# A change to a kernel

A Trainium2 kernel in raw Bass. Each change is traced through the code before it is run; then its result is given, and at the end why.

## The inputs

The reference program's inputs, by name, type and shape:

~~~text
x: float32 [3125, 128]
src: int32 [103125]
dst: int32 [103125]
L0_gnn_Wl1: float32 [128, 128]
L0_gnn_bl1: float32 [128]
L0_gnn_Wr1: float32 [128, 128]
L0_gnn_Wl2: float32 [128, 128]
L0_gnn_bl2: float32 [128]
L0_gnn_Wr2: float32 [128, 128]
L1_gnn_W_self: float32 [128, 128]
L1_gnn_b_self: float32 [128]
L1_gnn_W_neigh: float32 [128, 128]
L1_gnn_b_neigh: float32 [128]
L2_gnn_W_neigh1: float32 [128, 128]
L2_gnn_W_self1: float32 [128, 128]
L2_gnn_b_self1: float32 [128]
L2_gnn_W_neigh2: float32 [128, 128]
L2_gnn_W_self2: float32 [128, 128]
L2_gnn_b_self2: float32 [128]
L2_gnn_W_neigh3: float32 [128, 128]
L2_gnn_W_self3: float32 [128, 128]
L2_gnn_b_self3: float32 [128]
L3_gnn_Wq: float32 [128, 128]
L3_gnn_bq: float32 [128]
L3_gnn_Wk: float32 [128, 128]
L3_gnn_bk: float32 [128]
L3_gnn_Wv: float32 [128, 128]
L3_gnn_bv: float32 [128]
L3_gnn_Wo: float32 [128, 128]
L3_gnn_bo: float32 [128]
L3_gnn_gamma1: float32 [128]
L3_gnn_beta1: float32 [128]
L3_gnn_gamma2: float32 [128]
L3_gnn_beta2: float32 [128]
~~~

## The kernel

This version passes the check below. Parts that the changes do not touch are left out, as marked.

~~~python
from contextlib import ExitStack
import concourse.bass as bass
from concourse import mybir
F32 = mybir.dt.float32
BF16 = mybir.dt.bfloat16
I32 = mybir.dt.int32
ALU = mybir.AluOpType
ACT = mybir.ActivationFunctionType
AX = mybir.AxisListType
ENG = mybir.EngineType
P = 128
N = 3125
E = 103125
D = 128
H = 8
DH = D // H
# ... lines 17 to 25 left out
GC = 4
GS = 6
GE = GC * GS * P
NG = -(-E // GE)
# ... lines 30 to 57 left out
class Num:
    def __init__(self, c, k=None, m=2):
        self.c, self.k, self.m = c, k, m
    def __add__(self, n):
        return Num(self.c + n, self.k, self.m)
    def __sub__(self, n):
        return self + -n
    def value(self, scale=1):
        return self.c * scale if self.k is None else self.k * (self.m * scale) + self.c * scale
    def slot(self, n=2):
        return self.c % n
    def count(self, engine, sem, held=None):
        if self.c > 0:
            engine.wait_ge(sem, self.value())
            if held is not None:
                engine.sem_inc(held, 1)
    def landed(self, engine, sems, held=None):
        if self.c >= 0:
            n = len(sems)
            turn = (self.c // n + 1) * 16
            engine.wait_ge(sems[self.slot(n)], turn if self.k is None else self.k * (self.m // n * 16) + turn)
            if held is not None:
                engine.sem_inc(held, 1)
class Chain:
    def __init__(self, engine, sem):
        self.engine, self.sem, self.steps, self.turned = engine, sem, 0, 0
# ... lines 84 to 87 left out
    def wait(self, number):
        self.engine.wait_ge(self.sem, self.turned + number)
    def settle(self):
        self.engine.wait_ge(self.sem, self.turned + self.steps)
    def step(self, ins):
        self.start(ins)
        self.settle()
    def loop(self, turns, per_turn, body):
        start = self.steps
        with self.engine.Fori(0, turns) as k:
            self.turned = k * per_turn
            body(k)
            assert self.steps - start == per_turn, (self.steps - start, per_turn)
        self.turned = 0
# ... lines 102 to 104 left out
        before = chain.steps
# ... lines 106 to 114 left out
        before = chain.steps
# ... lines 116 to 130 left out
def rows(tensor, dt):
    return tensor[bass.ds(dt.value(P), P), :]
ALL = tuple(range(PASSES))
def program(nc, t):
    with ExitStack() as ctx:
# ... lines 136 to 151 left out
        v.bases = ctx.enter_context(nc.sbuf_tensor("group_bases", [1, LEAD + NG + 4], I32))
        v.iota = ctx.enter_context(nc.sbuf_tensor("iota_f", [P, P], F32))
        v.first_index = ctx.enter_context(nc.sbuf_tensor("first_index", [P, (GS - 1) * GC], I32))
        v.lane = ctx.enter_context(nc.sbuf_tensor("lane_f", [P, 1], F32))
# ... lines 156 to 166 left out
    def __init__(self, whole, start=0):
        self.whole, self.at = whole, start
# ... lines 169 to 179 left out
def phase(nc, stack, tag="", clear=False):
    handles = []
    def sb(name, shape, dt=F32):
        return stack.enter_context(nc.sbuf_tensor(name + tag, shape, dt))
    def ps(name, n):
        return [stack.enter_context(nc.psum_tensor(f"{name}{i}{tag}", [P, 512], F32)) for i in range(n)]
    def sem(name):
        if not clear:
            return stack.enter_context(nc.semaphore(name + tag))
# ... lines 189 to 196 left out
def build_counts(nc, t, v, counts):
# ... lines 198 to 200 left out
    with ExitStack() as ctx:
        sb, ps, sem = phase(nc, ctx, "_build", clear=True)
# ... lines 203 to 216 left out
        one, zero = sb("one", [P, 1]), sb("zero", [P, 1])
# ... lines 218 to 240 left out
        base_row = sb("group_first", [1, LEAD + NG + 4], I32)
        gap = sb("gap", [1, NG])
# ... lines 243 to 247 left out
        consts, start_ready, keys_ready = sem("consts"), sem("start_ready"), sem("keys_ready")
# ... lines 249 to 257 left out
        held = sem("held")
        block = ctx.enter_context(nc.Block())
        @block.sync
        def _(sp):
# ... lines 262 to 279 left out
            sp.dma_start(v.first_index[:, :], t["src_cols"][:, 0:(GS - 1) * GC]).then_inc(first_in, 16)
# ... lines 281 to 283 left out
        def _(pool):
# ... lines 285 to 288 left out
            chain.step(nc.gpsimd.tensor_copy(iota_wide[:, :, :], iota_b[:, :].unsqueeze(2).to_broadcast([P, KW, 4])))
            nc.gpsimd.memset(one[:, :], 1.0).then_inc(consts, 1)
# ... lines 291 to 299 left out
            def make_lanes():
                chain.step(nc.gpsimd.iota(v.iota[:, :].bitcast(I32), [[1, P]], base=0, channel_multiplier=0))
                chain.step(nc.gpsimd.tensor_copy(v.iota[:, :], v.iota[:, :].bitcast(I32)))
                chain.step(nc.gpsimd.iota(v.lane[:, :].bitcast(I32), [[1, 1]], base=0, channel_multiplier=1))
                chain.step(nc.gpsimd.tensor_copy(v.lane[:, :], v.lane[:, :].bitcast(I32)))
# ... lines 305 to 317 left out
            def differences(g):
                g.count(pool, right_ready)
                (g - 1).count(pool, left_ready)
                lows = low_b[:, 0:2 * STREAM].rearrange("p (h m) -> p h m", h=2)[:, :, bass.ds(g.value(GB), BY_POOL)]
                nc.gpsimd.tensor_tensor(square[:, g.slot(), :, :].rearrange("p (h c) n -> p h c n", h=2)[:, :, 0:BY_POOL, :],
                                        place.unsqueeze(1).unsqueeze(1).to_broadcast([P, 2, BY_POOL, P]),
                                        lows.unsqueeze(3).to_broadcast([P, 2, BY_POOL, P]), ALU.subtract).then_inc(diff_ready, 1)
# ... lines 325 to 333 left out
        def _(dve):
# ... lines 335 to 347 left out
            nc.vector.tensor_tensor(row_rel[:, :, :], dst_rows[:, :, :], row_base[:, :].unsqueeze(2).to_broadcast([P, CR, P]),
                                    ALU.subtract).then_inc(rel_ready, 1)
            nc.vector.tensor_tensor(col_rel[:, :], dst_cols[:, :], col_base[:, :], ALU.subtract).then_inc(rel_ready, 1)
            chain.step(nc.vector.tensor_tensor(gap[:, :], v.bases[:, LEAD + 1:LEAD + NG + 1], v.bases[:, LEAD:LEAD + NG], ALU.subtract))
            chain.step(nc.vector.tensor_reduce(gap_flag[:, 0:1], gap[:, :], AX.X, ALU.max))
            chain.step(nc.vector.tensor_scalar(gap_flag[:, 0:1], gap_flag[:, 0:1], float(P), None, ALU.is_gt))
            chain.step(nc.vector.tensor_scalar(gap_flag[:, 1:2], v.bases[:, LEAD + NG - 1:LEAD + NG], float(LASTBASE), None, ALU.is_lt))
# ... lines 355 to 364 left out
            dve.wait_ge(consts, 1)
# ... lines 366 to 369 left out
            chain.step(nc.vector.scalar_tensor_tensor(more, far, float(PAD_DST - 1), here, ALU.min, ALU.is_equal))
# ... lines 371 to 383 left out
            def sides(g):
                keys = key_b[:, 0:2 * STREAM].rearrange("p (h m) -> p h m", h=2)[:, :, bass.ds(g.value(GB), GB)]
                nc.vector.tensor_tensor(right[:, g.slot(), :, :, :], iota_wide[:, :, :].unsqueeze(1).to_broadcast([P, 2, KW, 4]),
                                        keys.unsqueeze(2).to_broadcast([P, 2, KW, 4]), ALU.is_equal).then_inc(right_ready, 1)
# ... lines 388 to 418 left out
        def _(act):
            act.wait_ge(zero_ready, 1)
            nc.scalar.activation(zeros_act, zero[:, :].to_broadcast([P, ends[3] - ends[2]]), ACT.Copy).then_inc(act_zeroed, 1)
            act.wait_ge(consts, 1)
            act.wait_ge(keys_ready, 1)
            def two_squares(g):
                (g - 1).count(act, left_ready)
                both = square[:, g.slot(), :, :].rearrange("p (h c) n -> p h (c n)", h=2)
                for h in range(2):
                    chunk = bass.ds(g.value(GB) + h * STREAM + BY_POOL, 1)
                    nc.scalar.activation(both[:, h, BY_POOL * P:GB * P], place, ACT.Square, bias=low[:, chunk],
                                         scale=-1.0).then_inc(squares_ready, 1)
            def other_squares(g):
                both = square[:, g.slot(), :, :].rearrange("p (h c) n -> p h (c n)", h=2)
                (g + 1).count(act, diff_ready)
                nc.scalar.activation(both[:, :, 0:BY_POOL * P], both[:, :, 0:BY_POOL * P], ACT.Square).then_inc(squares_ready, 1)
            def one_hot(g):
                act.wait_ge(squares_ready, g.value(3) + 3)
                if g.c > 1:
                    act.wait_ge(mm_done, (g - 1).value(GB))
                nc.scalar.activation(left[g.slot()][:, :, :], square[:, g.slot(), :, :], ACT.Relu, bias=one[:, :],
                                     scale=-1.0).then_inc(left_ready, 1)
            def step(g):
                two_squares(g + 1)
                one_hot(g)
                other_squares(g + 1)
# ... lines 445 to 454 left out
        def _(pe):
            def turn(k, flag=False):
                for j in range(UB // GB):
                    g = Num(j, k, UB // GB)
                    pe.wait_ge(right_ready, g.value() + 1)
# ... lines 460 to 476 left out
def dense_layers(nc, t, v, counts, by_edge=False):
    RING = 4
    with ExitStack() as ctx:
        sb, ps, sem = phase(nc, ctx, "_by_edge" if by_edge else "", clear=by_edge)
# ... lines 481 to 488 left out
        bias = [sb("bias_even", [P, 2 * D]), sb("bias_odd", [P, D])]
        inv = sb("inv_count", [P, NT])
        one = sb("one_f", [P, 1])
# ... lines 492 to 511 left out
        consts = sem("pass_consts")
# ... lines 513 to 523 left out
        held = sem("held")
# ... lines 525 to 536 left out
        def sync_passes(sp, passes):
            def load_weights(p):
                for n, name in enumerate(WEIGHTS[p]):
                    sp.dma_start(weights[p % 2][:, n * D:n * D + D], t[name]).then_inc(w_in[p % 2], 16)
                for n, name in enumerate(BIASES[p]):
                    sp.dma_start(bias[p % 2][:, n * D:n * D + D], t[name].partition_broadcast(P)).then_inc(w_in[p % 2], 16)
            def load(p, dt):
                n = nth(ALL, p, dt)
                if p:
                    k = nth(S_IN, p, dt)
                    (k - 1).count(sp, out_ready, held)
                    nth(ALL, p - 1, dt).landed(sp, s_st, held)
                    sp.dma_start(s_in[:, k.slot(), :], rows(v.s[(p - 1) % 2], dt)).then_inc(s_ld[k.slot()], 16)
                if p in X_IN:
                    (n - (RING - 1)).count(sp, h_ready, held)
                    if p:
                        (nth(X_OUT, p, dt) - RING).landed(sp, x_st, held)
                    if p > 2:
                        nth(X_OUT, {3: 2, 6: 3}[p], dt).landed(sp, x_st, held)
# ... lines 556 to 608 left out
                def step(dt):
                    first = dt.k is None and dt.c == 0
                    if not (p == 0 and dt.k is None and dt.c < 2):
                        load_next(p, dt)
                    if p and first:
                        sp.wait_ge(d_done, NT * p)
                        sp.wait_ge(s_ready, NT * p)
                        if p < 6:
                            load_weights(p + 1)
                    stage(lambda d: store_x(p, d), dt, LAG[p][0] + 1)
                    stage(lambda d: store_h(p, d), dt, LAG[p][1] + 1)
                    stage(lambda d: store(p, d), dt, min(LAG[p][3] + 2, PEELED - 1))
                    stage(lambda d: store_queries(p, d), dt, PEELED - 1)
# ... lines 622 to 624 left out
            for sem_, n in ((s_st, nth(ALL, 6, Num(NT - 1))), (x_st, nth(X_OUT, 6, Num(NT - 1))), (h_st, Num(NT - 1)),
                            (q_st, Num(NT - 1))):
                for back in range(len(sem_)):
                    (n - back).landed(sp, sem_, held)
        def pool_passes(pool, passes):
            chain = pool_chain
            if 0 in passes:
                chain.step(nc.gpsimd.memset(y3[0][:, :, YW:YW + 2], 1.0))
                chain.step(nc.gpsimd.memset(one[:, :], 1.0))
                chain.step(nc.gpsimd.memset(root[:, :], 0.5))
                nc.gpsimd.memset(inv_root[:, :], -0.5).then_inc(consts, 1)
                pool.wait_ge(consts, 1)
            if by_edge:
                chain.step(nc.gpsimd.memset(z_in[:, :, :], 0.0))
                nc.gpsimd.memset(one[:, :], 1.0).then_inc(z_zeroed, 1)
# ... lines 640 to 662 left out
            def self_term(p, dt):
# ... lines 664 to 667 left out
                (n - 2).landed(pool, s_st)
                nc.gpsimd.tensor_tensor(s_out[:, n.slot(), 0:D], ys[:, n.slot(), D:2 * D], bias[p % 2][:, 0:D],
                                        ALU.add).then_inc(s_ready, 1)
            for p in passes:
                if p:
                    weights_landed(pool, p)
                if p == 2:
                    nc.gpsimd.tensor_tensor(bias[0][:, 0:D], bias[0][:, 0:D], bias[0][:, D:2 * D], ALU.add).then_inc(bias_summed, 1)
                    pool.wait_ge(bias_summed, 1)
                def step(dt):
                    new_x, norm, _, last = LAG[p]
                    if p < 6:
                        stage(lambda d: self_term(p, d), dt, last + 1)
                    stage(lambda d: h_norm(p, d), dt, norm)
                    stage(lambda d: deviation(p, d), dt, new_x)
                    stage(lambda d: sum_norm(p, d), dt, 0)
                over_tiles(chain, step, LAG[p][3] + 1)
        def tensor_passes(pe, passes):
            chain = pe_chain
            pe.wait_ge(consts, 1)
# ... lines 688 to 710 left out
            def product(p, dt, source):
                width = YW + 1 if p == 1 else YW
                return nc.tensor.matmul(bank(p, dt)[:, 0:width], counts[:, bass.ds(dt.value(P) + source * NA, P)],
                                        y3[(p - 1) % 2][:, source, 0:width], start=source == 0, stop=source == NT - 1)
            def source_for_first_tiles(d):
                (d + 1).count(pe, y_ready)
                for n in range(AHEAD):
                    nc.tensor.matmul(z_bank[n][:, 0:YW + 1], counts[:, bass.ds(d.value(NA) + n * P, P)],
                                     y3[0][:, bass.ds(d.value(), 1), 0:YW + 1].rearrange("p a d -> p (a d)"),
# ... lines 720 to 778 left out
                def step(dt):
                    if p and (dt.k is not None or dt.c < NT):
                        neighbour_sum(p, dt)
                        return
                    filling = dt.k is None and NT <= dt.c and 0 < p < 6 and not by_edge
                    if filling and dt.c == NT:
                        begin(p + 1, FILL[p][0])
                    stage(lambda d: transpose(p, d), dt, TURNED[p])
                    if filling:
                        begin(p + 1, FILL[p][1])
                    stage(lambda d: products(p, d), dt, TURNED[p])
                    if filling:
                        begin(p + 1, FILL[p][2])
                    if p == 0 and not by_edge:
                        stage(source_for_first_tiles, dt, PEELED - 1)
# ... lines 794 to 796 left out
        def scalar_passes(act, passes):
            chain = act_chain
            act.wait_ge(consts, 1)
            if 0 in passes and not by_edge:
                chain.step(nc.scalar.activation(stat[:, 0, LOG1:LOG1 + 1], one[:, :], ACT.Ln))
            def col(n, i):
                return stat[:, n.slot(RING), i:i + 1]
            def turned(p, dt):
# ... lines 805 to 808 left out
            def second(p, dt):
                n = nth(ALL, p, dt)
                if p < 6:
# ... lines 812 to 814 left out
                    nc.scalar.activation(y3[p % 2][:, bass.ds(dt.value(), 1), 0:D].rearrange("p a d -> p (a d)"),
                                         d_bank[n.slot()][:, 0:D], ACT.Copy)
                    nc.scalar.activation(ys[:, n.slot(), :], d_bank[n.slot()][:, 0:2 * D], ACT.Copy).then_inc(ys_ready, 1)
            def query_part(p, dt):
                if p == 6:
# ... lines 820 to 822 left out
                    else:
                        (dt - 2).landed(act, q_st)
                    nc.scalar.activation(q_part[:, dt.slot(), 0:D], qkv[:, dt.slot(), 2 * D:3 * D], ACT.Copy,
                                         scale=float(DH) ** -0.5).then_inc(part_ready, 1)
            def sum_squares(p, dt):
                n = nth(ALL, p, dt)
                if p in NORMED:
                    k = nth(S_IN, p, dt)
                    (k + 1).count(act, out_ready)
                    nc.scalar.activation(junk[:, :], out[:, n.slot(), :], ACT.Square, accum_out=col(n, SS)).then_inc(ss_ready, 1)
# ... lines 833 to 838 left out
            def next_h(p, dt):
                n = nth(ALL, p, dt)
                (n - 1).count(act, t_done)
                if p == 6:
                    (dt - 2).landed(act, h_st)
# ... lines 844 to 846 left out
                if p == 1:
                    (nth(NORMED, p, dt) + 1).count(act, power_ready)
                    nc.scalar.activation(h_out, out[:, n.slot(), :], ACT.Relu, scale=col(n, FAC)).then_inc(h_ready, 1)
                if p in (4, 5):
                    (nth(S_IN, p, dt) + 1).count(act, out_ready)
                    nc.scalar.activation(h_out, out[:, n.slot(), :], ACT.Relu).then_inc(h_ready, 1)
                if p in X_IN:
# ... lines 854 to 856 left out
                    ins = nc.scalar.activation(plain[:, n.slot(), :] if p == 2 else h_out, x_now, ACT.Relu, bias=col(n, NB),
                                               scale=col(n, RSTD))
                    if p != 2:
                        ins.then_inc(h_ready, 1)
                    else:
                        chain.step(ins)
                        nc.scalar.activation(junk[:, :], plain[:, n.slot(), :], ACT.Square, accum_out=col(n, SS2)).then_inc(ss2_ready, 1)
                        (dt + 1).count(act, ss2_ready)
            def logs(p, dt):
                n = nth(ALL, p, dt)
                if p == 2:
                    (nth(SCALED, p, dt) + 1).count(act, clip_ready)
                    chain.step(nc.scalar.activation(col(n, LOG1), col(n, CLIP), ACT.Ln, bias=one[:, :]))
                    nc.scalar.activation(col(n, LOG2), col(n, CLIP), ACT.Ln, bias=one[:, :], scale=-1.0).then_inc(fn_ready, 1)
            def log_map(p, dt):
                n = nth(ALL, p, dt)
                h_out = h[:, n.slot(), :]
                if p == 2:
                    (dt + 1).count(act, fac_ready)
                    nc.scalar.activation(h_out, plain[:, n.slot(), :], ACT.Copy, scale=col(n, FAC)).then_inc(h_ready, 1)
            for p in passes:
                def step(dt):
                    new_x, norm, log, last = LAG[p]
                    if p in (0, 1, 6):
                        stage(lambda d: turned(p, d), dt, TURNED[p])
                    stage(lambda d: log_map(p, d), dt, log)
                    if norm:
                        stage(lambda d: next_h(p, d), dt, norm)
                    stage(lambda d: tanh(p, d), dt, new_x)
                    if p not in (0, 1, 6):
                        stage(lambda d: turned(p, d), dt, TURNED[p])
                    stage(lambda d: second(p, d), dt, last)
                    stage(lambda d: sum_squares(p, d), dt, 0)
                    stage(lambda d: logs(p, d), dt, norm)
                    if p == 6:
                        stage(lambda d: query_part(p, d), dt, last + 2)
                    if not norm:
                        stage(lambda d: next_h(p, d), dt, norm)
                over_tiles(chain, step, LAG[p][3] + 2 * (p == 6))
        def vector_passes(dve, passes):
# ... lines 897 to 899 left out
            def new_out(p, dt):
                n = nth(ALL, p, dt)
                this = out[:, n.slot(), :]
                if p:
# ... lines 904 to 907 left out
                    inv_now = inv[:, bass.ds(dt.value(), 1)]
# ... lines 909 to 914 left out
                    k.landed(dve, s_ld)
# ... lines 916 to 919 left out
            def new_x(p, dt):
# ... lines 921 to 926 left out
                if p:
# ... lines 928 to 937 left out
                    k.landed(dve, x_ld)
# ... lines 939 to 943 left out
                else:
                    k.landed(dve, x_ld)
                chain.step(nc.vector.bn_stats(stat[:, n.slot(RING), BN], x_now))
                dve.sem_inc(held, 1)
# ... lines 948 to 967 left out
            def second(p, dt):
                n = nth(ALL, p, dt)
                nth(ALL, p, dt).count(dve, y_ready)
                if p < 6:
                    part = [y3[p % 2][:, bass.ds(dt.value(), 1), i * D:i * D + D].rearrange("p a d -> p (a d)") for i in range(PARTS)]
# ... lines 973 to 981 left out
            def biased(p, dt):
                n = nth(ALL, p, dt)
                (n + 1).count(dve, d_done)
                (n - 2).landed(dve, s_st)
                if by_edge:
                    (dt - 2).landed(dve, q_st)
                chain.step(nc.vector.tensor_tensor(qkv[:, dt.slot(), 0:2 * D], d_bank[n.slot()][:, 0:2 * D], bias[p % 2][:, :], ALU.add))
                nc.vector.tensor_tensor(qkv[:, dt.slot(), 2 * D:3 * D], d_bank[n.slot()][:, 2 * D:3 * D], bq, ALU.add).then_inc(qkv_ready, 1)
            def input_step(dt):
                last = LAG[0][3] + 1
                if exists(dt, 0):
                    dt.landed(dve, x_ld)
                    seen = chain.start(nc.vector.bn_stats(stat[:, dt.slot(RING), BN], x_in[:, dt.slot(RING), :]))
                if exists(dt, last):
                    split = dt - last
                    parts = [y3[0][:, bass.ds(split.value(), 1), i * D:i * D + D].rearrange("p a d -> p (a d)") for i in range(PARTS)]
# ... lines 998 to 1000 left out
                if exists(dt, 0):
                    chain.wait(seen)
                    dve.sem_inc(held, 1)
# ... lines 1004 to 1015 left out
                def step(dt):
                    if p == 0:
                        input_step(dt)
                        return
                    x, norm, log, last = LAG[p]
                    stage(lambda d: log_factor(p, d), dt, log)
                    if norm > x:
                        stage(lambda d: norm_bias(p, d), dt, norm)
                    if x:
                        stage(lambda d: new_x(p, d), dt, x)
                    stage(lambda d: new_out(p, d), dt, 0)
                    stage(lambda d: log_argument(p, d), dt, norm)
                    if not x:
                        stage(lambda d: new_x(p, d), dt, x)
                    stage(lambda d: second(p, d), dt, last + 1 + 2 * (p == 6))
                    if p == 6:
                        stage(lambda d: biased(p, d), dt, last + 1)
# ... lines 1033 to 1047 left out
def attention(nc, t, v, counts):
    RG = GS
    LEAD_OF_GATHERS = 3
    PAIR = 2 * GS
    WIDE = GC * P
    BN, MV, LOG, RSTD = slice(0, 6), slice(6, 8), 8, 9
    with ExitStack() as ctx:
        room = Room(counts)
        sb, ps, sem = phase(nc, ctx)
        rows_kv = room.take("rows_kv", [P, RG, GC, 2 * D])
        rel_wide = room.take("rel_wide", [P, 2, GE], BF16)
        spread = room.take("spread", [P, 2, GE], BF16)
# ... lines 1060 to 1067 left out
        n2, n2T = room.take("n2", [P, D]), room.take("n2T", [P, D])
        out_sum, res = room.take("out_sum", [P, D]), room.take("res", [P, 2, D])
        src_cols = sb("a_src", [P, NC], I32)
        index = sb("a_index", [P, RG, GC], I32)
        score, clipped = sb("a_score", [P, 2, GC * H]), sb("a_clipped", [P, 2, GC * H])
        first_wide = sb("a_first", [P, LEAD + NG + 4], I32)
# ... lines 1074 to 1079 stand in the diff
        gamma1, beta1 = sb("a_gamma1", [P, D]), sb("a_beta1", [P, D])
        gamma2, beta2 = sb("a_gamma2", [P, 1]), sb("a_beta2", [P, 1])
        bo, ones_row = sb("a_bo", [1, D]), sb("a_ones", [1, P])
        q_bank, acc_bank, p_bank = ps("aq_bank", 2), ps("acc_bank", 2), ps("ap_bank", 2)
        eye = sb("a_eye", [P, P], BF16)
        (t_bank,), (c_bank,) = ps("at_bank", 1), ps("ac_bank", 1)
        src_ld, cols_ld, w_ld = sem("a_src_ld"), sem("a_cols_ld"), sem("a_w_ld")
        wide_ld, q_ld, h_ld, x_ld = ([sem(f"{n}{i}") for i in range(2)] for n in ("a_wide_ld", "a_q_ld", "a_h_ld", "a_x_ld"))
        out_st = sem("a_out_st")
        gathered = [sem(f"a_gathered{i}") for i in range(RG)]
        consts = sem("a_consts")
        index_ready, spread_ready, shift_ready = sem("a_index"), sem("a_spread"), sem("a_shift")
        q_done, prod_done, sum_done, clip_done, exp_done = (sem(f"a_{n}") for n in ("q_done", "prod", "sum", "clip", "exp"))
        pick_done, msg_done, agg_done, acc_done, total_ready = (sem(f"a_{n}") for n in ("pick", "msg", "agg", "acc", "total"))
        turned, eye_ready = sem("a_turned"), sem("a_eye_ready")
# ... lines 1095 to 1097 left out
        held = sem("a_held")
        block = ctx.enter_context(nc.Block())
        def steps_from(i, k=None):
            return Num(i, k, PAIR), Num(i // GS, k, 2), i % GS
        def sub(s):
            return s.k is not None or 0 <= s.c < NS
        def group(g):
            return g.k is not None or 0 <= g.c < NG
        def by_power(g):
            return g.k is None and g.c >= NG - 2
        def over_steps(step, chain=None, per_turn=0):
            for i in range(PAIR):
                step(*steps_from(i))
            def turn(k):
                for i in range(PAIR):
                    step(*steps_from(PAIR + i, k))
            turns = NG // 2 - 2
            if chain is None:
                return turn, turns
            chain.loop(turns, per_turn, turn)
        def tail(step):
            for i in range(PAIR * (NG // 2 - 1), PAIR * (NG // 2) + GS + 3):
                step(*steps_from(i))
        @block.sync
        def _(sp):
# ... lines 1123 to 1130 left out
            def load_wide(g):
                (g - 1).count(sp, spread_ready, held)
                sp.dma_start(rel_wide[:, g.slot(), :], v.rel_rows[bass.ds(g.value(GE), GE)].partition_broadcast(P)).then_inc(
                    wide_ld[g.slot()], 16)
            def load_queries(g, base):
                if g.c >= 2:
                    sp.wait_ge(q_done, (g - 1).value(GS))
                    sp.sem_inc(held, 1)
                sp.dma_start(queries[:, g.slot(), :], v.query_parts[bass.ds(base, P), :]).then_inc(q_ld[g.slot()], 16)
            def load_h(g, base):
                (g - 1).count(sp, h1_ready, held)
                sp.dma_start(h_in[:, g.slot(), :], v.h[bass.ds(base, P), :]).then_inc(h_ld[g.slot()], 16)
            def load_x(g, base):
                (g - 1).count(sp, res_ready, held)
                sp.dma_start(x_in[:, g.slot(), :], v.x[2][bass.ds(base, P), :]).then_inc(x_ld[g.slot()], 16)
            def store(g, base):
                (g + 1).count(sp, res_ready, held)
                if g.c >= 1:
                    sp.wait_ge(out_st, g.value(16))
                    sp.sem_inc(held, 1)
                sp.dma_start(t["out"][bass.ds(base, P), :], res[:, g.slot(), :]).then_inc(out_st, 16)
            def turn(g, regs, i):
                if group(g + 1):
                    load_wide(g + 1)
                    load_queries(g + 1, regs[i + 3])
                if group(g):
                    load_h(g, regs[i + 2])
                if group(g - 2):
                    store(g - 2, regs[i])
                if group(g):
                    load_x(g, regs[i + 2])
            regs = bases(0)
            load_wide(Num(0))
            load_queries(Num(0), regs[2])
            sp.dma_start(wo[:, :], t["L3_gnn_Wo"]).then_inc(w_ld, 16)
            sp.dma_start(bo[:, :], t["L3_gnn_bo"].rearrange("(a n) -> a n", a=1)).then_inc(w_ld, 16)
            sp.dma_start(gamma1[:, :], t["L3_gnn_gamma1"].partition_broadcast(P)).then_inc(w_ld, 16)
            sp.dma_start(beta1[:, :], t["L3_gnn_beta1"].partition_broadcast(P)).then_inc(w_ld, 16)
            sp.dma_start(gamma2[:, :], t["L3_gnn_gamma2"].rearrange("(p a) -> p a", a=1)).then_inc(w_ld, 16)
# ... lines 1170 to 1172 left out
            with sp.Fori(0, NG // 2 - 2) as k:
                regs = bases(1, k)
                for i in range(2):
                    turn(Num(2 + i, k, 2), regs, i)
            for p in range(NG // 2 - 1, NG // 2 + 1):
                regs = bases(p)
                for i in range(2):
                    turn(Num(2 * p + i), regs, i)
            sp.wait_ge(out_st, NG * 16)
        @block.gpsimd
        def _(pool):
# ... lines 1184 to 1189 stand in the diff
                    (s - (RG - 1)).count(pool, msg_done, held)
                    (s - (LEAD_OF_GATHERS - 1)).count(pool, prod_done, held)
                    preloaded = s.k is None and s.c < RG - 1
                    for c in range(GC):
                        column = v.first_index[:, s.c * GC + c:s.c * GC + c + 1] if preloaded else index[:, j, c:c + 1]
                        nc.gpsimd.indirect_dma_start(rows_kv[:, j, c, :], None, v.kv,
                                                     bass.IndirectOffsetOnAxis(column, 0)).then_inc(gathered[j], 16)
            turn, turns = over_steps(step)
# ... lines 1198 to 1202 left out
            for g in range(NG - 2, NG):
# ... lines 1204 to 1206 left out
                    nc.gpsimd.tensor_tensor(stat[:, i, RSTD:RSTD + 1], stat[:, i, LOG:LOG + 1], inv_root[:, :],
                                            ALU.pow).then_inc(ready, 1)
        @block.scalar
        def _(act):
            chain = Chain(act, act_steps)
# ... lines 1212 to 1218 stand in the diff
                chain.step(nc.scalar.activation(stat[:, i, LOG:LOG + 1], stat[:, i, MV.start + 1:MV.stop], ACT.Ln, bias=eps[:, :]))
                nc.scalar.activation(stat[:, i, RSTD:RSTD + 1], stat[:, i, LOG:LOG + 1], ACT.Exp, scale=-0.5).then_inc(ready, 1)
            def step(s, g, j):
                if sub(s):
                    (s + 1).count(act, clip_done)
                    (s - 2).count(act, agg_done)
                    nc.scalar.activation(msg[:, s.slot(3), :, D:TW], clipped[:, s.slot(), :].rearrange("p (c h) -> p c h", c=GC),
                                         ACT.Exp).then_inc(exp_done, 1)
                if sub(s):
                    (s + 1).count(act, turned)
                    nc.scalar.activation(pick[:, s.slot(3), :, :], p_bank[s.slot()][:, :].rearrange("p (c n) -> p c n", c=GC),
# ... lines 1230 to 1235 stand in the diff
                    (g1 + 1).count(act, acc_done)
                    (g1 - 1).count(act, h1_ready)
                    nc.scalar.activation(total[:, g1.slot(), :], acc_bank[g1.slot()][:, 0:TW], ACT.Copy).then_inc(total_ready, 1)
                if j == 0 and group(g2):
                    (g2 + 1).count(act, t_done)
                    g2.count(act, c_done)
                    nc.scalar.activation(n2T[:, :], t_bank[:, 0:P], ACT.Identity, bias=beta2[:, :], scale=gamma2[:, :]).then_inc(n2T_ready, 1)
                if j == 3 and group(g1) and not by_power(g1):
# ... lines 1244 to 1250 stand in the diff
            pe.wait_ge(consts, 3)
            pe.wait_ge(eye_ready, 1)
            pe.wait_ge(w_ld, 96)
            def step(s, g, j):
                if sub(s):
                    if j == 0:
                        (g + 1).count(pe, spread_ready)
                        g.landed(pe, q_ld)
                    (s - 1).count(pe, prod_done)
                    for c in range(GC):
                        for i in range(PARTS):
                            ins = nc.tensor.matmul(q_bank[s.slot()][:, c * P:c * P + P],
                                                   spread[:, g.slot(), (j * GC + c) * P:(j * GC + c) * P + P],
                                                   queries[:, g.slot(), i * D:i * D + D], start=i == 0, stop=i == PARTS - 1)
                    ins.then_inc(q_done, 1)
                    (s - 1).count(pe, pick_done)
                    for c in range(GC):
                        ins = nc.tensor.matmul(p_bank[s.slot()][:, c * P:c * P + P],
                                               spread[:, g.slot(), (j * GC + c) * P:(j * GC + c) * P + P], eye[:, :],
                                               start=True, stop=True)
                    ins.then_inc(turned, 1)
                s2 = s - 2
                if sub(s2):
                    ga = g if j >= 2 else g - 1
                    if j == 2:
                        (ga - 1).count(pe, total_ready)
                    (s2 + 1).count(pe, msg_done)
                    (s2 + 1).count(pe, pick_done)
                    (s2 + 1).count(pe, exp_done)
                    for c in range(GC):
                        ins = nc.tensor.matmul(acc_bank[ga.slot()][:, 0:TW], pick[:, s2.slot(3), c, :], msg[:, s2.slot(3), c, :],
                                               start=j == 2 and c == 0, stop=False)
                    ins.then_inc(agg_done, 1)
                g1, g2 = g - 1, g - 2
                ending = g.k is None and g.c == NG
                if j == (0 if ending else 1) and group(g1):
                    (g1 + 1).count(pe, shift_ready)
                    g1.count(pe, total_ready)
                    nc.tensor.matmul(acc_bank[g1.slot()][:, 0:TW], shift[:, g1.slot(), :], total[:, (g1 - 1).slot(), :],
                                     start=False, stop=True).then_inc(acc_done, 1)
                if j == 0 and group(g2):
                    (g2 + 1).count(pe, n2_ready)
                    g2.count(pe, n2T_ready)
                    nc.tensor.transpose(t_bank[:, 0:P], n2[:, :], v.ident[:, :]).then_inc(t_done, 1)
                if j == 1 and group(g2):
                    (g2 + 1).count(pe, n2T_ready)
                    g2.count(pe, res_ready)
                    nc.tensor.matmul(c_bank[:, 0:D], n2T[:, :], wo[:, :], start=True, stop=False)
                    nc.tensor.matmul(c_bank[:, 0:D], ones_row[:, :], bo[:, :], start=False, stop=True).then_inc(c_done, 1)
            turn, turns = over_steps(step)
            with pe.Fori(0, turns) as k:
                turn(k)
            tail(step)
        @block.vector
        def _(dve):
            chain = Chain(dve, dve_steps)
            dve.wait_ge(cols_ld, 16)
            nc.vector.tensor_copy(eye[:, :], v.ident[:, :]).then_inc(eye_ready, 1)
# ... lines 1309 to 1320 stand in the diff
                                        shift_col[:, bass.ds(g.value(), 1)].to_broadcast([P, P]), ALU.is_equal).then_inc(shift_ready, 1)
            def attended(g):
                tot = total[:, g.slot(), :]
                (g + 1).count(dve, total_ready)
                chain.step(nc.vector.tensor_scalar(den[:, 0, :], tot[:, D:TW], 0.001, None, ALU.add))
                chain.step(nc.vector.reciprocal(den[:, 1, :], den[:, 0, :]))
                chain.step(nc.vector.tensor_tensor(h1[:, :].rearrange("p (h d) -> p h d", h=H), tot[:, 0:D].rearrange("p (h d) -> p h d", h=H),
                                                   den[:, 1, :].unsqueeze(2).to_broadcast([P, H, DH]), ALU.mult))
                g.landed(dve, h_ld)
# ... lines 1330 to 1332 left out
                dve.sem_inc(held, 1)
                nc.vector.bn_aggr(stat[:, 0, MV], stat[:, 0, BN]).then_inc(var1, 1)
            def normed(y, x, i):
                return nc.vector.scalar_tensor_tensor(y, x, stat[:, i, MV.start:MV.start + 1],
                                                      stat[:, i, RSTD:RSTD + 1].to_broadcast([P, D]), ALU.subtract, ALU.mult)
# ... lines 1338 to 1343 left out
            def first_norm(g):
# ... lines 1345 to 1352 left out
                dve.sem_inc(held, 1)
                nc.vector.bn_aggr(stat[:, 1, MV], stat[:, 1, BN]).then_inc(var2, 1)
            def second_norm(g):
                (g + 1).count(dve, rstd2)
                if not by_power(g):
                    refine(1)
                g.count(dve, t_done)
                normed(n2[:, :], h2[:, g.slot(), :], 1).then_inc(n2_ready, 1)
            def result(g):
                (g + 1).count(dve, c_done)
# ... lines 1363 to 1371 stand in the diff
                if sub(s):
                    turn = (s.c // RG + 1) * 16 * GC
                    dve.wait_ge(gathered[j], turn if s.k is None else s.k * (PAIR // RG * 16 * GC) + turn)
                    (s + 1).count(dve, q_done)
                    nc.vector.tensor_tensor(prod[:, :].rearrange("p (c d) -> p c d", c=GC), q_bank[s.slot()][:, :].rearrange("p (c d) -> p c d", c=GC),
                                            rows_kv[:, j, :, 0:D], ALU.mult).then_inc(prod_done, 1)
                    (s + 1).count(dve, prod_done)
                    nc.vector.tensor_reduce(score[:, s.slot(), :], prod[:, :].rearrange("p (n d) -> p n d", d=DH), AX.X,
                                            ALU.add).then_inc(sum_done, 1)
                if sub(s1):
                    (s1 + 1).count(dve, exp_done)
                    wide = msg[:, s1.slot(3), :, :]
                    nc.vector.tensor_tensor(wide[:, :, 0:D].rearrange("p c (h d) -> p c h d", h=H),
                                            rows_kv[:, (j - 1) % RG, :, D:2 * D].rearrange("p c (h d) -> p c h d", h=H),
                                            wide[:, :, D:TW].unsqueeze(3).to_broadcast([P, GC, H, DH]), ALU.mult).then_inc(msg_done, 1)
                if sub(s):
# ... lines 1388 to 1395 stand in the diff
                if j == (0 if ending else 3) and group(g1):
                    attended(g1)
                if j == (1 if ending else 2) and group(g2):
                    result(g2)
                if j == (2 if ending else 4) and group(g1):
                    first_norm(g1)
                if j == (3 if ending else 5) and group(g1):
                    second_norm(g1)
            over_steps(step, chain, 2 * 15)
            tail(step)
def add_by_edge(nc, t, v, sb, stack, tag, bank, table=None):
# ... lines 1407 to 1419 left out
    same, before = sb("same", [P, P], dt), sb("before", [P, P])
# ... lines 1421 to 1425 left out
    cols_in, consts, low_ready, zeroed, tables_ready, landed, row_in, staged = (sem(n) for n in ("cols_in", "consts", "low_ready", "zeroed", "tables_ready", "landed", "row_in", "staged"))
    got, clip_ready, exp_ready, msg_ready = (sem(n) for n in ("got", "clip", "exp", "msg"))
    summed, new_ready, dve_steps, pool_steps, held = (sem(n) for n in ("summed", "new", "dve", "pool", "held"))
# ... lines 1429 to 1433 left out
    def chunk_before(engine, k):
        if not isinstance(k, int):
            engine.wait_ge(landed, k * 16)
    with nc.Block() as block:
        @block.sync
        def _(sp):
            sp.dma_start(src_cols[:, :], t["src_cols"]).then_inc(cols_in, 16)
            sp.dma_start(dst_cols[:, :], t["dst_cols"]).then_inc(cols_in, 16)
            sp.wait_ge(consts, 1)
# ... lines 1443 to 1446 left out
            sp.sem_inc(tables_ready, 1)
            def chunk(k):
                chunk_before(sp, k)
                sp.sem_inc(held, 1)
                sp.dma_start(dst_row[:, :], t["dst_flat"][bass.ds(k * P, P)].partition_broadcast(P)).then_inc(row_in, 16)
            over_chunks(sp, chunk)
            sp.wait_ge(landed, NCE * 16)
        @block.gpsimd
        def _(pool):
# ... lines 1456 to 1459 left out
            nc.gpsimd.affine_select(out=lower[:, :], in_=ones[:, :], compare_op=ALU.is_gt, fill=0.0, base=0,
                                    pattern=[[-1, P]], channel_multiplier=1).then_inc(consts, 1)
            pool.wait_ge(tables_ready, 1)
            def chunk(k):
                pool.wait_ge(staged, k + 1)
                pool.sem_inc(held, 1)
# ... lines 1466 to 1472 left out
                pool.sem_inc(held, 1)
                nc.gpsimd.indirect_dma_start(v.totals, bass.IndirectOffsetOnAxis(target[:, :], 0), new[:, :], None,
                                             bounds_check=NP - 1, oob_is_err=False).then_inc(landed, 16)
# ... lines 1476 to 1499 left out
        def _(dve):
# ... lines 1501 to 1505 left out
            dve.wait_ge(consts, 1)
            def chunk(k):
# ... lines 1508 to 1510 left out
                chain.step(nc.vector.tensor_scalar(same[:, :], dst_row[:, :], dst_f[:, at], None, ALU.is_equal))
# ... lines 1512 to 1514 left out
                if attend:
# ... lines 1516 to 1521 left out
                    nc.vector.tensor_tensor(msg[:, 0:D].rearrange("p (h d) -> p h d", h=H),
                                            rows_in[:, D:2 * D].rearrange("p (h d) -> p h d", h=H),
                                            msg[:, D:TW].unsqueeze(2).to_broadcast([P, H, DH]), ALU.mult).then_inc(msg_ready, 1)
# ... lines 1525 to 1540 left out
def attention_by_edge(nc, t, v, work):
    with ExitStack() as ctx:
# ... lines 1543 to 1547 left out
        with ExitStack() as edge:
# ... lines 1549 to 1552 left out
            with nc.Block() as block:
                @block.sync
                def _(sp):
                    sp.dma_start(rows_[:, :], v.totals[0:P, :]).then_inc(ld, 16)
                    with sp.Fori(1, NT) as k:
                        sp.wait_ge(copied, k)
                        sp.sem_inc(held, 1)
                        sp.dma_start(rows_[:, :], v.totals[bass.ds(k * P, P), :]).then_inc(ld, 16)
                @block.vector
                def _(dve):
                    with dve.Fori(0, NT) as k:
                        dve.wait_ge(ld, k * 16 + 16)
                        nc.vector.tensor_copy(wide[:, :].rearrange("p (h d) -> p h d", h=H),
                                              rows_[:, D:TW].unsqueeze(2).to_broadcast([P, H, DH])).then_inc(widened, 1)
# ... lines 1567 to 1579 left out
def finish(nc, t, v, sums, tag=""):
    with ExitStack() as ctx:
        sb, ps, sem = phase(nc, ctx, tag)
# ... lines 1583 to 1600 left out
        BN, MV, VE, RSTD = slice(0, 6), slice(6, 8), 8, 9
        a_bank, b_bank, c_bank = ps("fa_bank", 2), ps("fb_bank", 2), ps("fc_bank", 2)
        w_in, consts = sem("f_w_in"), sem("f_consts")
# ... lines 1604 to 1609 left out
        held = sem("f_held")
        block = ctx.enter_context(nc.Block())
        @block.sync
        def _(sp):
# ... lines 1614 to 1622 left out
            def store(dt, n=P):
                (dt + 1).count(sp, res_ready, held)
                sp.dma_start(t["out"][bass.ds(dt.value(P), n), :], res[0:n, dt.slot(RING), :]).then_inc(st[dt.slot(RING)], 16)
            def step(dt):
                stage(load_h, dt, 0)
                stage(load_x, dt, 1)
                stage(store, dt, LAST)
            over_tiles(Chain(sp, sp_steps), step, LAST - 1)
            store(Num(NT - 1), N - (NT - 1) * P)
            for back in range(RING):
                Num(NT - 1 - back).landed(sp, st, held)
        @block.gpsimd
        def _(pool):
            chain = Chain(pool, pool_steps)
            chain.step(nc.gpsimd.memset(ones_row[:, :], 1.0))
            nc.gpsimd.memset(inv_root[:, :], -0.5).then_inc(consts, 1)
            pool.wait_ge(consts, 1)
            pool.wait_ge(w_in, 16 * 6)
            def deviation(i):
                def one(dt):
# ... lines 1643 to 1646 left out
                return one
            def scale(dt):
# ... lines 1649 to 1652 left out
            def result(dt):
                (dt + 1).count(pool, total_ready)
                dt.landed(pool, x_ld)
                (dt - RING).landed(pool, st)
                nc.gpsimd.tensor_tensor(res[:, dt.slot(RING), :], total[:, dt.slot(), :], x_in[:, dt.slot(RING), :],
                                        ALU.add).then_inc(res_ready, 1)
            def step(dt):
                stage(deviation(0), dt, FIRST)
                stage(scale, dt, SECOND + 1)
                stage(result, dt, LAST)
                stage(deviation(1), dt, SECOND)
            over_tiles(chain, step, LAST)
        @block.tensor
        def _(pe):
            pe.wait_ge(w_in, 16 * 6)
            pe.wait_ge(consts, 1)
# ... lines 1669 to 1682 left out
            def step(dt):
                stage(transpose_values, dt, 0)
                stage(transpose_normed, dt, SECOND + 1)
                stage(product, dt, SECOND + 1)
            over_tiles(Chain(pe, sp_steps), step, LAST)
        @block.scalar
        def _(act):
# ... lines 1690 to 1693 left out
            def relu(dt):
                (dt + 1).count(act, c_done)
                (dt - 1).count(act, total_ready)
                nc.scalar.activation(prod[:, dt.slot(), :], c_bank[dt.slot()][:, 0:D], ACT.Relu).then_inc(prod_ready, 1)
            def step(dt):
                stage(relu, dt, LAST)
                stage(copy, dt, SECOND + 1)
            over_tiles(Chain(act, act_steps), step, LAST)
        @block.vector
        def _(dve):
            chain = Chain(dve, dve_steps)
            dve.wait_ge(w_in, 16 * 6)
            def step(dt):
# ... lines 1707 to 1716 left out
                if on[1]:
                    (first + 1).count(dve, a_done)
                    first.landed(dve, h_ld)
                    nc.vector.tensor_tensor(h1_now, a_bank[first.slot()][:, 0:P], h_in[:, first.slot(RING), :],
                                            ALU.add).then_inc(a_read, 1)
                if on[0]:
                    at = bass.ds(values.value(P), P)
# ... lines 1724 to 1741 left out
                if on[1]:
                    chain.wait(bn0_step)
                    dve.sem_inc(held, 1)
# ... lines 1745 to 1756 left out
                if on[2]:
                    chain.wait(bn1_step)
                    dve.sem_inc(held, 1)
# ... lines 1760 to 1763 left out
def kernel(**inputs):
# ... lines 1765 to 1768 left out
    for name, a in inputs.items():
# ... lines 1770 to 1775 left out
        elif name == "dst":
            arrays["dst_flat"] = np.pad(a, (0, NC * P + 2 * P - E), constant_values=PAD_DST)
            a = arrays["dst_flat"][0:NC * P]
            edge_first = a[GE:NG * GE:GE]
            arrays["group_first"] = np.pad(edge_first, (LEAD + 1, 4), constant_values=((0, N),))
            arrays["chunk_first"] = np.pad(np.repeat(np.pad(edge_first, (1, 0)), GC * GS), (0, NC - NG * GC * GS))
# ... lines 1782 to 1793 left out
~~~

## The check

Each version is built for the chip and then run in the instruction-level simulator with its race detector on. The run must end, and the outputs must be finite and agree with the reference within bounds. A version can fail by a data race, a semaphore race, a deadlock, NaN or inf, wrong values, a read of memory that it has not written, or a refusal by the build. The simulator fills memory that was never written with NaN and refuses most reads of bytes that still belong to an earlier tile. The race detector takes semaphore waits and drains, with what follows from them, as order. Queue order serves between TensorE's matmuls and transposes, except in the row-tile case below; on another engine it does not order a compute instruction's write after an earlier compute instruction's read, whatever the distance. It also counts as data races, when nothing orders them, two engines on one PSUM bank and 32-partition quadrant, reads included; two matmuls from different row tiles of one tiling mode into one bank and quadrant; and two Pool instructions in which different Q7 cores both read or both write the same 16 partitions, the cores being counted from each operand's start partition. A wait on an engine's compute instruction covers its earlier compute instructions. Most reads of SBUF or PSUM bytes last written under another tensor's name are refused, padding included.

## Change 1, to the kernel above

~~~diff
--- before.py
+++ after.py
@@ -1074,6 +1074,7 @@
         based = sb("a_based", [P, LEAD + NG + 4])
         shift_col = sb("a_shift_col", [P, NG])
         den = sb("a_den", [P, 2, H])
+        apart, one = sb("a_apart", [P, GE], BF16), sb("a_one", [P, 1])
         stat = sb("a_stat", [P, 2, 12])
         eps, inv_root = sb("a_eps", [P, 1]), sb("a_inv_root", [P, 1])
         wo = sb("a_wo", [P, D])
@@ -1184,6 +1185,7 @@
             nc.gpsimd.memset(total[:, 1, :], 0.0).then_inc(consts, 1)
             nc.gpsimd.memset(ones_row[:, :], 1.0).then_inc(consts, 1)
             nc.gpsimd.memset(eps[:, :], EPS_LN).then_inc(consts, 1)
+            nc.gpsimd.memset(one[:, :], 1.0).then_inc(consts, 1)
             def step(s, g, j):
                 if sub(s):
                     (s - (RG - 2)).count(pool, index_ready, held)
@@ -1212,7 +1214,14 @@
             act.wait_ge(src_ld, 16)
             def stage_index(s, j):
                 nc.scalar.activation(index[:, j, :], src_cols[:, bass.ds(s.value(GC), GC)], ACT.Copy).then_inc(index_ready, 1)
-            act.wait_ge(consts, 3)
+            act.wait_ge(consts, 4)
+            def spread_queries(g):
+                g.landed(act, wide_ld)
+                chain.step(nc.scalar.activation(apart[:, :], rel_wide[:, g.slot(), :], ACT.Square, bias=v.lane[:, :], scale=-1.0))
+                if g.c >= 2:
+                    act.wait_ge(turned, (g - 1).value(GS))
+                nc.scalar.activation(spread[:, g.slot(), :], apart[:, :], ACT.Relu, bias=one[:, :], scale=-1.0).then_inc(spread_ready, 1)
+            spread_queries(Num(0))
             act.wait_ge(w_ld, 96)
             def rstd(g, i, var, ready):
                 (g + 1).count(act, var)
@@ -1230,6 +1239,8 @@
                                          ACT.Copy).then_inc(pick_done, 1)
                 if sub(s + (RG - 1)):
                     stage_index(s + (RG - 1), (j - 1) % RG)
+                if j == 1 and group(g + 1):
+                    spread_queries(g + 1)
                 g1, g2 = g - 1, g - 2
                 ending = g.k is None and g.c == NG
                 if j == (0 if ending else 2) and group(g1):
@@ -1244,7 +1255,7 @@
                     rstd(g1, 0, var1, rstd1)
                 if j == 4 and group(g1) and not by_power(g1):
                     rstd(g1, 1, var2, rstd2)
-            over_steps(step, chain, 4)
+            over_steps(step, chain, 6)
             tail(step)
         @block.tensor
         def _(pe):
@@ -1309,12 +1320,6 @@
             chain.step(nc.vector.tensor_scalar(based[:, :], first_wide[:, :], float(LASTBASE), None, ALU.min))
             chain.step(nc.vector.tensor_tensor(shift_col[:, :], based[:, LEAD - 1:LEAD - 1 + NG], based[:, LEAD:LEAD + NG], ALU.subtract))
             chain.step(nc.vector.tensor_scalar(shift_col[:, :], shift_col[:, :], v.lane[:, :], None, ALU.add))
-            def spread_queries(g):
-                g.landed(dve, wide_ld)
-                if g.c >= 2:
-                    dve.wait_ge(turned, (g - 1).value(GS))
-                nc.vector.tensor_tensor(spread[:, g.slot(), :], rel_wide[:, g.slot(), :], v.lane[:, 0:1].to_broadcast([P, GE]),
-                                        ALU.is_equal).then_inc(spread_ready, 1)
             def shift_nodes(g):
                 (g - 1).count(dve, acc_done)
                 nc.vector.tensor_tensor(shift[:, g.slot(), :], v.iota[:, :],
@@ -1363,9 +1368,8 @@
                 chain.step(nc.vector.scalar_tensor_tensor(out_sum[:, :], c_bank[:, 0:D], 0.0, h2[:, g.slot(), :], ALU.max, ALU.add))
                 g.landed(dve, x_ld)
                 if g.c >= 2:
-                    dve.wait_ge(out_st, (g - 1).value(16))
+                    dve.wait_ge(out_st, g.value(16))
                 nc.vector.tensor_tensor(res[:, g.slot(), :], out_sum[:, :], x_in[:, g.slot(), :], ALU.add).then_inc(res_ready, 1)
-            spread_queries(Num(0))
             dve.wait_ge(w_ld, 96)
             def step(s, g, j):
                 s1 = s - 1
@@ -1388,8 +1392,6 @@
                     (s + 1).count(dve, sum_done)
                     nc.vector.tensor_scalar(clipped[:, s.slot(), :], score[:, s.slot(), :], -5.0, 5.0, ALU.max, ALU.min).then_inc(clip_done, 1)
                 g1, g2 = g - 1, g - 2
-                if j == 1 and group(g + 1):
-                    spread_queries(g + 1)
                 if j == 0 and group(g):
                     shift_nodes(g)
                 ending = g.k is None and g.c == NG
~~~

### Trace

1. The hunks, in order.
 - Allocations: adds `apart` (`a_apart`, [P, GE] BF16) and `one` (`a_one`, [P, 1] F32).
 - Pool: a fourth memset, of `one`, incrementing `consts`.
 - ACT prelude: `consts` wait 3 to 4; `spread_queries` on ACT (Square into `apart`, Relu into `spread`, `spread_ready`), called for group 0.
 - ACT step: `spread_queries(g + 1)` at j == 1.
 - ACT loop: `per_turn` 4 to 6.
 - DVE: `spread_queries` and its two calls go, with their `wide_ld` and `turned` waits.
 - DVE `result`: `out_st` wait from `(g - 1).value(16)` to `g.value(16)`.

2. Space. GE = 4*6*128 = 3072, so `apart` takes 6144 bytes per partition and `one` 4. The large attention buffers come from `room.take`, inside `counts`; the printed `sb` tensors are small. The total cannot be formed, because many allocations are left out; nothing printed shows it near the limit.

3. Values. For integers lane and rel, Square gives (lane - rel)^2: 0 on a match, at least 1 otherwise. Rounding to BF16 keeps 0 at 0 and anything at or above 1 at or above 1. Relu of 1 - apart gives 1 or 0. The Trainium skill states that ACTIVATE computes func(scale*in + bias), takes [P, 1] pointer biases, and budgets square and relu at 1 ULP. The same pair of functions already builds `left`. `rel_wide` was already BF16, so its exactness is unchanged. The one-hot matches is_equal.

4. Who writes the operands first? `one` is memset by Pool, and ACT waits `consts` at 4. The four Pool memsets are `total`, `ones_row`, `eps`, `one`; the fourth is the last. PE still waits 3, met by the first three, and it uses `ones_row` and `total`. `v.lane` was written in `make_lanes` in an earlier block. `apart` is written whole by Square before Relu reads it. `rel_wide` is covered by `g.landed(act, wide_ld)`. No unwritten read appears.

5. Square to Relu on ACT: is the read ordered? `chain.step` starts Square and then settles on `act_steps`, so Relu starts after Square is complete. The reverse matter is the next Square overwriting `apart` while the previous Relu may still read it. ACT queue order does not count here.
 - Group 1: at g = 0, j = 1, ACT has passed `(s + 1).count(act, clip_done)`. The clip follows `sum_done`, `prod_done` and `q_done`; PE's q matmul waited `(g + 1).count(pe, spread_ready)` = 1, the Relu of group 0.
 - Middle, group 10 at g = 9: clip of step 55 needs q_done 56, and PE waited `spread_ready` 10, the Relu of group 9.
 - Last, group 33 at g = 32: `spread_ready` 33 the same way.
 The chain closes every trip, including those without `rstd`.

6. Writes to `spread`. Group G reuses the slot of G-2. ACT waits `turned` at (G-1)*6; for G = 10 that is 54, the eye matmuls of groups 0 to 8. The q matmuls for the slot precede them on PE, where queue order serves. In the loop G.c is 3 or 4, so the condition always holds. For `rel_wide`, SP's `(g - 1).count(sp, spread_ready, held)` for load 10 needs 9, so the Relu of group 8, and with it the earlier Square, is done. This also puts each `wide_ld` increment on a slot after the preceding wait on that slot.

7. Chain count. Per group in the loop: one step in `spread_queries`, and one Ln in each of two `rstd` calls. Two groups give 6, matching `per_turn`. DVE's `spread_queries` used no chain step, so 2*15 stays right. After the loop the step bookkeeping is in left-out lines, common to every chain.

8. Could ACT at g, j = 1 wait for ever? It needs load_wide(g+1) from SP turn g. That needs SP turn g-1 past store(g-3) and load_x(g-1), both `res_ready` g-2, which is `result(g-3)` at DVE step g-1, j = 2. That is earlier than ACT's point. `turned` at 6g was already passed, since ACT took `turned` 6g+2 for its pick. PE needs the spread only at group g+1. No cycle.

9. The new `out_st` wait: does store(g-1) depend on result(g)? NG = 34; the loop runs 15 turns, groups 2 to 31. In the loop, `g2.c` is 0 or 1, so `if g.c >= 2` emits no wait before or after the change. In the tail, result(30) waits 480, stores 0 to 29. Store(29) is in SP turn 31, needing `res_ready` 30, set at DVE step 31. Result(33), at g = 35, j = 2, waits 528, so store(32), in turn 34, which loads nothing and needs `res_ready` 33. No cycle. Store(30) needs result(30), so its increments come after this wait.

10. Did the removed DVE waits protect `res` in the loop? The old DVE wait on wide(g+1) at j = 1 put result(2k) behind SP's odd store wait. ACT now takes it after the exp, and DVE at j = 2 needs only that exp, so this path disappears. What remains includes `g.landed(dve, x_ld)`: load_x(g) is issued after store(g-2) in the same turn. Result(3) at g = 5 never had the other path: store(1) is in turn 3, store(2) has c = 0 and no wait, store(3) waits only after load_wide(6). Odd groups can therefore rest on that same x load. The check says a wait on an engine's compute instruction covers its earlier compute instructions. The skill warns that DMA completion on hardware is not FIFO, so this is the soft place. The even groups now stand exactly where the odd ones stood.

11. Other DVE reuse. `out_sum`, `prod` and `score` are still covered by DVE's waits on `prod_done` and `sum_done`, and by `c_done` behind `res_ready`. Nothing else relied on the removed waits.

12. Forecast. Order, counts and values hold for the moved work. The riskiest new access is Square rewriting `apart`, closed by `clip_done` back through `q_done` to `spread_ready`. The residual doubt is `res` against the output store, weakened for even groups but left on the same `x_ld` order as the odd ones. A pass is expected.

Verdict before the run: it passes the check (chance of passing: 77 in 100).

### Result

The version failed with a data race.

~~~text
RaceCondition: Single-core race (core 0)
WRITE(out) without proper synchronization with prior op WRITE(out) that updates a_out_st to 32, but this WRITE only waited on a_out_st >= 16. Both are SDMA packets (numbered per (queue, engine) ring, over the whole run, in the order their producers registered them): prior is packets on HWDGE queue of SP (qSPDynamicHW) engines 0,1,2,3,4,5,6,7,8,9,10,11,12,13,14,15 (#617 on engine 0); current is packets on HWDGE queue of SP (qSPDynamicHW) engines 0,1,2,3,4,5,6,7,8,9,10,11,12,13,14,15 (#622 on engine 0): the two DMAs spray these bytes over their engines differently (or the simulator does not know [cut]
Prior Instruction I-13293 :  SP DMACopy out=[dt.float32@out_set:R[SP_tmp_13291][[128, 128], [1, 128]], R64[SP_bcreg1_lo:SP_bcreg1_hi]] in=[dt.float32@counts_set+18288:[[39264, 128], [1, 128]], R64[SP_bcreg1_lo:SP_bcreg1_hi]] queue=qSPDynamicHW mode=Copy oob_is_err=True cce_op=AluOpType.bypass single_packet=False ant_dge_precooked=True  update:S[a_out_st]+=16
Current Instruction I-13252 :  SP DMACopy out=[dt.float32@out_set:R[SP_tmp_13250][[128, 128], [1, 128]], R64[SP_bcreg1_lo:SP_bcreg1_hi]] in=[dt.float32@counts_set+18160:[[39264, 128], [1, 128]], R64[SP_bcreg1_lo:SP_bcreg1_hi]] queue=qSPDynamicHW mode=Copy oob_is_err=True cce_op=AluOpType.bypass single_packet=False ant_dge_precooked=True  update:S[a_out_st]+=16
~~~

## Trying a fix

The prior write takes a_out_st to 32, so it is store(1), from the second slot of `res` (+18288). The current write, from +18160, had waited for only 16: it is store(2). In the loop store(g - 2) gets c = 0 for even groups, so `if g.c >= 1` emits no wait; only store(1)'s wait for 16 precedes. The output windows can overlap. Formerly result(2) on DVE followed `g.landed(dve, wide_ld)` for group 5, a load queued behind store(1); that likely supplied the order. Removing DVE's `spread_queries` set the fault off, while x_ld of group 2 was queued before store(1). Every store must finish before the next. Waiting after each store gives this with a positive count and also covers `res` before load_x. The message's spray clause is cut.

~~~diff
--- before.py
+++ after.py
@@ -1147,8 +1147,7 @@
             def store(g, base):
                 (g + 1).count(sp, res_ready, held)
-                if g.c >= 1:
-                    sp.wait_ge(out_st, g.value(16))
-                    sp.sem_inc(held, 1)
                 sp.dma_start(t["out"][bass.ds(base, P), :], res[:, g.slot(), :]).then_inc(out_st, 16)
+                sp.wait_ge(out_st, (g + 1).value(16))
+                sp.sem_inc(held, 1)
             def turn(g, regs, i):
                 if group(g + 1):
~~~

Store(g) now completes, at 16(g + 1), before SP issues load_x or another store. Even and odd groups are alike, and x_ld also carries the end of the read of `res` to DVE. The count is positive on every trip, and the increment it needs comes from a DMA already issued, so no cycle arises. The tail counts on DVE keep their values. The remaining risk is another order that the removed DVE wait supplied, perhaps through left-out lines. Chance of passing: 86 in 100.

The patched version passed the check.

The pass confirms that the missing order lay between the stores, not that the `wide_ld` wait had supplied it before; that stays likely. The patched version was not run on a chip. It cures the fault but adds more order than needed: SP holds load_x and the next loads until the store lands. Dropping only `if g.c >= 1` would keep that overlap, untested. `if g.c >= 2` in `result` has the same slip, now covered through `x_ld`.

## Why change 1 failed

The deciding rule, in the Trainium skill, is that DMA issue order does not order two writes; a completion increment lands only after the earlier writes on its own SDMA engine. Hence a wait for a later load that uses all 16 engines could stand in for a wait on the store, as DVE's `wide_ld` wait likely did. A chip could keep the earlier store's older rows where the windows overlap (not run).

The trace in hindsight. Step 10 came closest and went wrong: "Did the removed DVE waits protect `res` in the loop?" It saw that "this path disappears" and that "store(2) has c = 0 and no wait", but tested only the reuse of `res`. No step asked what orders store(2) against store(1) in `t["out"]`.

Running SP's turns 3 and 4 shows it. Turn 3 issues load_wide(4), load_queries(4), load_h(3), store(1), load_x(3). Turn 4 issues load_wide(5), load_queries(5), load_h(4), store(2). Without DVE's wait for wide(5), result(2) rests only on loads issued before store(1).

"The even groups now stand exactly where the odd ones stood" is false: DVE also waited for load_wide(6) at g = 5, j = 1, issued after store(1) and store(2), and the change removes that wait too. Step 11's "Nothing else relied on the removed waits" is false, because the order of store(2) after store(1) likely did. Step 9's arithmetic holds, but it asked about a cycle and the place of later increments, not about the order of two stores.

To carry over. When a wait on a DMA load moves to another engine, list the earlier DMAs of that queue whose completion it implied, and check that each later access that conflicts with them, such as a store to overlapping DRAM rows, is still ordered after them by a wait of its own or by one that implies it, reading conditions such as `g.c >= 1` with the loop's constants.
